# A change to a kernel

A Trainium2 kernel in raw Bass. Each change is traced through the code before it is run; then its result is given, and at the end why.

## The inputs

The reference program's inputs, by name, type and shape:

~~~text
x: float32 [32, 128, 2048]
cond_128: float32 [32, 128]
fside_S_0: float32 [128]
L0_cond_weight: float32 [128, 32, 9]
L0_cond_c_weight: float32 [128, 128]
L1_cond_W0: float32 [128, 128]
L1_cond_b0: float32 [128]
L1_cond_W1: float32 [128, 128]
L1_cond_b1: float32 [128]
L1_cond_W2: float32 [128, 8]
L1_cond_b2: float32 [8]
L1_cond_weight: float32 [8, 128, 128, 1]
L1_cond_bias_k: float32 [8, 128]
L2_cond_W0: float32 [128, 128]
L2_cond_b0: float32 [128]
L2_cond_W1: float32 [128, 128]
L2_cond_b1: float32 [128]
L2_cond_W2: float32 [128, 8]
L2_cond_b2: float32 [8]
L2_cond_weight: float32 [8, 128, 128, 1]
L2_cond_bias_k: float32 [8, 128]
L3_cond_weight: float32 [128, 32, 9]
L3_cond_c_weight: float32 [128, 128]
~~~

## The kernel

This version passes the check below. Parts that the changes do not touch are left out, as marked.

~~~python
from contextlib import ExitStack
import concourse.bass as bass
from concourse import mybir
F32 = mybir.dt.float32
F32R = mybir.dt.float32r
ALU = mybir.AluOpType
ACT = mybir.ActivationFunctionType
AX = mybir.AxisListType
N, C, L = 32, 128, 2048
G = 4
GC = C // G
TAPS, PAD = 9, 4
PH = C // GC
S = L // PH
BLK = 64
ROWS = S // BLK
ROW = (ROWS + 2) * BLK
PLAIN = 1
SHIFTS = TAPS + PH - 1
TURNS = 3 * SHIFTS
ORDER = [*range(PH, 2 * PH), *range(PH), *range(2 * PH, SHIFTS)]
# ... lines 22 to 27 stand in the diff
RELAY = G * DMA
SQ = 32
RUNS = 4
FINE = 5
ATT = 2 * K
BIAS = 2 * G + 1
MIXED = K + 1
SAMPLES = N // G
PLANED = 2
def conditioned_residual_kernel(nc, x, cond, side, conv0_w, ctx0_w, mix1, mix2, conv3_w, ctx3_w, out):
    ctx = ExitStack()
    with ctx:
        def sb(name, shape, dt=F32):
            return ctx.enter_context(nc.sbuf_tensor(name, shape, dt))
        def sem(name):
            return ctx.enter_context(nc.semaphore(name))
        x_in = [sb(f"x_in{i}", [C, L]) for i in range(2)]
        x_full = [sb(f"x_full{i}", [C, PH, ROW]) for i in range(2)]
        x_hi = [sb(f"x_hi{i}", [C, PH, ROW], F32R) for i in range(2)]
        x_lo = [sb(f"x_lo{i}", [C, PH, ROW], F32R) for i in range(2)]
        y_hi = sb("y_hi", [C, G, S], F32R)
# ... lines 49 to 54 stand in the diff
        taps_hi = [sb(f"taps_hi{l}", [C, SHIFTS, C], F32R) for l in range(2)]
        taps_lo = [sb(f"taps_lo{l}", [C, SHIFTS, C], F32R) for l in range(2)]
        mix1_w = sb("mix1_w", [C, K, C])
        mix2_wT = sb("mix2_wT", [C, K, C])
        mat1 = sb("mat1", [C, C])
        mat2T = sb("mat2T", [C, C])
        acc1 = sb("acc1", [C, C])
        acc2 = sb("acc2", [C, C])
        mat1_hi = sb("mat1_hi", [C, C], F32R)
        mat1_lo = sb("mat1_lo", [C, C], F32R)
        mat2T_parts = sb("mat2T_parts", [C, 2, C], F32R)
        prod_sum = sb("prod_sum", [C, C])
        prod = sb("prod", [C, 2, C], F32R)
        mix_w = [sb(f"mix_w{i}", [C, G, 2, C], F32R) for i in range(2)]
# ... lines 69 to 74 stand in the diff
        own_samples = sb("own_samples", [C, SAMPLES])
        o0, o1 = out_sb[0], out_sb[1]
        mlp_col = sb("mlp_col", [C, N + 5])
        side_col = mlp_col[:, N + 4:N + 5]
        condT = mlp_col[:, 0:N]
        taps_raw = [sb(f"taps_raw{l}", [C, TAPS, GC]) for l in range(2)]
        conv_in = [o0[:, 288 * l:288 * l + GC * TAPS].rearrange("o (c k) -> o c k", k=TAPS) for l in range(2)]
        columns = [o0[:, 576 + C * l:704 + C * l] for l in range(2)]
        of_group = sb("of_group", [C, G])
# ... lines 84 to 87 left out
        mlp_rows = out_planes[0:5, 0, 160:288]
# ... lines 89 to 107 left out
        ps = ctx.enter_context(nc.psum_tensor("ps", [C, 8, 512], F32))
# ... lines 109 to 124 left out
        taps_raw_step = [sem(f"taps_raw_step{l}") for l in range(2)]
# ... lines 126 to 139 left out
        bias_tab_done = sem("bias_tab_done")
# ... lines 141 to 169 left out
        conv0_done = sem("conv0_done")
# ... lines 171 to 176 left out
        prod_summed = sem("prod_summed")
# ... lines 178 to 181 left out
        first_lo = sem("first_lo")
        first_lo_pool = sem("first_lo_pool")
        mix_w_spread = [sem(f"mix_w_spread{i}") for i in range(2)]
        mix_done = sem("mix_done")
# ... lines 186 to 191 stand in the diff
        out_act = sem("out_act")
        out_dve = sem("out_dve")
        out_relaid = sem("out_relaid")
# ... lines 195 to 197 left out
        last_evac = [sem(f"last_evac{h}") for h in range(2)]
# ... lines 199 to 204 left out
        def wait(eng, s, value):
            if not isinstance(value, int) or value > 0:
                eng.wait_ge(s, value)
        class Step:
            def __init__(self, half, parity):
                self.half, self.parity, self.i = half, parity, 2 * half + parity
            def has(self, d):
                return not isinstance(self.half, int) or 0 <= self.i + d < N
            def at(self, i):
                return isinstance(self.half, int) and self.i == i
# ... lines 215 to 220 left out
        def bank(t, d):
            return G * t.par(d)
# ... lines 223 to 232 left out
        def half(h):
            return slice(h * S // 2, (h + 1) * S // 2)
        def rows_half(buf, h):
            return buf.rearrange("c p (a b) -> c p a b", a=ROWS)[:, :, :, h * BLK // 2:(h + 1) * BLK // 2]
        def x_half(buf, h):
            return buf[:, h * L // 2:(h + 1) * L // 2].rearrange("c (b a p) -> c p a b", p=PH, a=ROWS)
        def plain(t, d):
            return isinstance(t.half, int) and (t.i + d < PLAIN or t.i + d == N - 1)
        def home(t, d):
            return slice(1, S + 1) if plain(t, d) else slice(BLK, BLK + S)
        def edges(buf, above=slice(0, PH), below=slice(0, PH)):
            v = buf[:, :, :].rearrange("c p (a b) -> c p a b", b=BLK)
            return ((v[:, above, 0, 1:BLK], v[:, above, ROWS, 0:BLK - 1]),
                    (v[:, below, ROWS + 1, 0:BLK - 1], v[:, below, 1, 1:BLK]))
        def mixed(t, d):
# ... lines 248 to 253 stand in the diff
            return buf.rearrange("c (s p) -> c p s", p=PH) if plain(t, d) else \
                buf.rearrange("c (b a p) -> c p a b", p=PH, a=ROWS)
        def row_order(t, d, buf):
            return buf if plain(t, d) else buf.rearrange("c p (a b) -> c p a b", a=ROWS)
        z_last = (x_hi[0], x_lo[0])
        def z_home(t, d):
            return z_last if t.at(N - 1 - d) else (z_hi, z_lo)
        HALF = S // 2
        last_taps = x_in[0][:, 0:4 * HALF].rearrange("c (h g s) -> c h g s", h=2, g=2)
        last_mid = x_in[1][:, :].rearrange("c (h g s) -> c h g s", h=2, g=G)
        last_out = x_full[0][:, :, :].rearrange("c p s -> c (p s)")[:, 0:L].rearrange("c (h g s) -> c h g s", h=2, g=G)
        def blocks(mid):
            return mid.rearrange("c (p o b) -> c b o p", p=PH, o=SQ // PH)
        def columns_of(mid):
            return mid.rearrange("c (p r j) -> c j p r", p=PH, r=SQ)
        def positions(run):
            return run.rearrange("c (j s p) -> c j p s", s=SQ, p=PH)
# ... lines 271 to 278 stand in the diff
            return mix_w[0][rows(p), :, h, :].bitcast(F32), prod[:, h, :].bitcast(F32)
        def spreads(t, d):
            return RELAY * (t.pair(d) + t.par(d))
        @block.sync
        def _(sp):
            def load_x(t, d):
                b = t.i + d
                if isinstance(b, int) and b - 2 < PLANED:
                    wait(sp, x_lo_done, b - 1)
                else:
                    sp.wait_ge(x_planed, b - 1 - PLANED)
                sp.dma_start(x_in[t.par(d)][:, :], x[b]).then_inc(x_loaded[t.par(d)], DMA)
            def relay_out(t, d, phases=range(PH)):
                b = t.i + d
                sp.wait_ge(out_act, 2 * (b + 1))
# ... lines 294 to 300 stand in the diff
                sp.dma_start(out[b].rearrange("(g o) x -> o g x", g=G), out_sb[t.par(d)][:, :]).then_inc(out_stored[t.par(d)], DMA)
            def spread_first():
                sp.wait_ge(prod_hi_done, 1)
                for p in range(2):
                    sp.dma_start(*first_part(p, 0)).then_inc(first_hi, DMA)
                sp.wait_ge(prod_lo_done, 1)
                for p in range(2):
                    sp.dma_start(*first_part(p, 1)).then_inc(first_lo, DMA)
            def spread_mix_w(t, d):
                b = t.i + d
                sp.wait_ge(prod_hi_done, b + 1)
                sp.wait_ge(prod_lo_done, b + 1)
                wait(sp, mix_done, PH * (b - 1))
                for p in range(PH):
                    sp.dma_start(mix_w[t.par(d)][rows(p), :, :, :].rearrange("o g h z -> o g (h z)").bitcast(F32),
# ... lines 316 to 331 left out
            for l, m in enumerate((mix1, mix2)):
                sp.dma_start(mlp_w[l][0], m[0]).then_inc(hidden_w_in[0], DMA)
            sp.dma_start(mlp_rows[4:5, :], side.rearrange("(a c) -> a c", a=1)).then_inc(mlp_rows_in, DMA)
            for l, m in enumerate((mix1, mix2)):
                sp.dma_start(mlp_w[l][1], m[2]).then_inc(hidden_w_in[1], DMA)
            for l, w in enumerate((ctx0_w, ctx3_w)):
                sp.dma_start(ctx_in[l], w).then_inc(ctx_w_in[l], DMA)
            sp.dma_start(conv_in[1], conv3_w).then_inc(conv_w_in[1], DMA)
            sp.dma_start(mix2_in, mix2[6].rearrange("k o i -> o k i")).then_inc(mix2_arrived, DMA)
            sp.dma_start(mix1_w[:, :, :], mix1[6].rearrange("k o i -> o k i")).then_inc(mix1_arrived, DMA)
            sp.dma_start(x_in[1][:, :], x[1]).then_inc(x_loaded[1], DMA)
# ... lines 343 to 350 left out
            def store_group(h, g):
                if g >= 2:
                    sp.wait_ge(last_runs[h], g + 1)
                else:
                    sp.wait_ge(last_biased[h], g + 1)
# ... lines 356 to 363 left out
            sp.wait_ge(out_stored[0], DMA * (N // 2 - 1))
            sp.wait_ge(woven_stored, 2 * DMA)
            sp.wait_ge(out_stored[1], DMA * (N // 2 - 1 + 2 * G))
        @block.gpsimd
        def _(pool):
            def plane_x(t, d):
# ... lines 370 to 373 left out
                pool.wait_ge(conv0_done, G * (b - 1))
                x = x_full[t.par(d)]
                pool.tensor_copy(row_order(t, d, x[:, :, home(t, d)]), x_order(t, d, x_in[t.par(d)][:, :])).then_inc(x_planed, 1)
                if not plain(t, d):
                    pool.wait_ge(x_planed, b + 1 - PLANED)
                    for o, i in full_edges(x):
                        last = pool.tensor_copy(o, i)
                    last.then_inc(x_full_edged, 1)
            def weave_out(t, d):
                b = t.i + d
                pool.wait_ge(out_relaid, RELAY * (b + 1))
# ... lines 385 to 392 left out
            def first_planes(t, d):
# ... lines 394 to 396 left out
                for h in range(2):
# ... lines 398 to 402 left out
                    last = pool.tensor_copy(rows_half(x_full[t.par(d)][:, :, home(t, d)], h), x_half(x_in[t.par(d)], h))
                last.then_inc(x_planed, 1)
                pool.wait_ge(x_planed, 1)
                for o, i in full_edges(x_full[t.par(d)]):
                    last = pool.tensor_copy(o, i)
                last.then_inc(x_full_edged, 1)
# ... lines 409 to 419 left out
            for w in (taps_hi[0], taps_lo[0]):
                pool.memset(w[:, 0:PH - 1, :].bitcast(F32), 0.0).then_inc(taps_zeroed[0], 1)
                pool.memset(w[:, TAPS:SHIFTS, :].bitcast(F32), 0.0).then_inc(taps_zeroed[0], 1)
            for buf in x_hi + x_lo + [z_hi, z_lo]:
                pool.memset(buf[:, :, 0:S + 2:S + 1].bitcast(F32), 0.0).then_inc(halo_done, 1)
# ... lines 425 to 437 left out
            def end_rows(i):
                pool.wait_ge(conv0_done, G * (i + 1))
                for buf in (x_hi[i % 2], x_lo[i % 2]):
                    pool.memset(buf[:, :, S + 1:S + 2].bitcast(F32), 0.0).then_inc(plain_ends, 1)
                if i == N - 3:
                    pool.memset(x_full[i % 2][:, :, S + 1:S + 2], 0.0).then_inc(plain_ends, 1)
            def store_woven(h):
                pool.wait_ge(halves_woven, h + 1)
                pool.dma_start(out[N - 2, :, h * L // 2:(h + 1) * L // 2].rearrange("(g o) x -> o g x", g=G),
# ... lines 447 to 464 stand in the diff
                b, p = t.i + d, t.par(d)
                act.wait_ge(x_planed, b + 1 - PLANED)
                act.wait_ge(conv0_done, G * (b - 1))
                act.activation(x_hi[p][:, :, home(t, d)], x_full[p][:, :, home(t, d)], ACT.Copy).then_inc(x_hi_done, 1)
                if not plain(t, d):
                    act.wait_ge(x_hi_done, b + 1)
                    for o, i in split_edges(t, d, x_hi[p]):
                        last = act.activation(o, i.bitcast(F32), ACT.Copy)
                    last.then_inc(x_hi_edged, 1)
            def edges_low_x(t, d):
                b, p = t.i + d, t.par(d)
                act.wait_ge(x_lo_done, b + 1)
                for o, i in split_edges(t, d, x_lo[p]):
                    last = act.activation(o, i.bitcast(F32), ACT.Copy)
# ... lines 479 to 488 stand in the diff
            def high_x1():
                act.wait_ge(x1_planed, 2)
                act.activation(x_hi[1][:, :, BLK:BLK + S], x_full[1][:, :, BLK:BLK + S], ACT.Copy).then_inc(x_hi_done, 1)
                act.wait_ge(x_hi_done, 2)
                for o, i in edges(x_hi[1]):
                    last = act.activation(o, i.bitcast(F32), ACT.Copy)
                last.then_inc(x_hi_edged, 1)
            def high_y(t):
                b = t.i
                for g in range(G):
                    act.wait_ge(conv0_done, G * b + g + 1)
                    act.activation(y_hi[:, g, :], ps[:, bank(t, 0) + g, :], ACT.Identity,
                                   bias=bias_tab[:, b, g:g + 1]).then_inc(y_hi_done, 1)
            def high_z(t):
                b = t.i
                if t.at(0):
                    act.wait_ge(bias_tab_done, 3)
                for h in range(2):
                    act.wait_ge(mix_done, PH * b + 2 * h + 2)
                    k = bank(t, 0) + 2 * h
                    act.activation(z_home(t, 0)[0][:, 2 * h:2 * h + 2, home(t, 0)], ps[:, k:k + 2, :], ACT.Identity,
                                   bias=bias_tab[:, b, 2 * G:BIAS]).then_inc(z_hi_done, 1)
            def evac_out(t, d):
                b = t.i + d
                wait(act, out_relaid, RELAY * b)
                for g in range(2):
                    act.wait_ge(conv3_done, G * b + g + 1)
                    act.activation(out_taps[:, g, :], ps[:, bank(t, d) + g, :], ACT.Identity,
                                   bias=bias_tab[:, b, G + g:G + g + 1]).then_inc(out_act, 1)
            def taps_high(l, p):
                act.wait_ge(taps_zeroed[l], 4)
# ... lines 520 to 525 stand in the diff
            def gelus(m):
                act.wait_ge(hidden_psum, m + 1)
                act.wait_ge(mlp_cols_done, 1)
                for l in range(2):
                    o, h = hid[l][m], ps[:, 6, 64 + 32 * (2 * m + l):96 + 32 * (2 * m + l)]
                    if m == 1:
                        o = o.rearrange("c (a n) -> c a n", a=G)
                        h = h.rearrange("c (a n) -> c a n", a=1).to_broadcast([C, G, N])
                    act.activation(o, h, ACT.Gelu, bias=mlp_b[l][m]).then_inc(hidden_done, 1)
            def mix2_transposed(h):
                act.wait_ge(mix2T_psum, h + 1)
                act.activation(mix2_wT[:, 4 * h:4 * h + 4, :].rearrange("i k o -> i (k o)"), ps[:, 4 + h, :],
                               ACT.Copy).then_inc(mix2T_done, 1)
            def high_mats(t, d):
                b = t.i + d
                act.wait_ge(prod_done, G * b)
                for n, (hi, mat) in enumerate(((mat1_hi[:, :], mat1), (mat2T_parts[:, 0, :], mat2T))):
                    act.wait_ge(mats_step, 2 * K * b + 2 * (K - 1) + n + 1)
                    act.activation(hi, mat[:, :], ACT.Copy).then_inc(mats_hi_done, 1)
            def one(t):
                if fine(t, 1):
                    high_mats(t, 1)
                if t.has(0):
                    high_y(t)
# ... lines 550 to 555 stand in the diff
                    evac_out(t, -1)
                    if t.at(1):
                        high_z(t)
                    if not plain(t, 1):
# ... lines 560 to 562 left out
                    if not plain(t, 0):
                        edges_z(t)
            def relay_last():
                act.wait_ge(out_act, 2 * (N - 1))
# ... lines 567 to 583 stand in the diff
                    act.wait_ge(out_relaid, RELAY * (N - 1))
                    act.wait_ge(out_stored[0], DMA * (N // 2 - 1))
                act.activation(x_half(out_sb[0], h), rows_half(out_planes[:, :, :], h), ACT.Copy).then_inc(halves_woven, 1)
            def product_out(t, d):
                act.wait_ge(prod_lo_done, t.i + d)
                act.wait_ge(prod_done, G * (t.i + d + 1))
                act.activation(prod_sum[:, :], prod_at(t, d)[:, 0, :], ACT.Copy).then_inc(prod_summed, 1)
# ... lines 591 to 595 left out
                       .then_inc(mlp_rows_in, DMA)
            act.wait_ge(ident_step, 3)
            act.activation(soft[0:1, 56:57], ones[0:1, 0:1], ACT.Gelu).then_inc(gelu_tables, 1)
            act.wait_ge(fold_done, 1)
# ... lines 600 to 607 stand in the diff
                act.activation(own_samples[rows(r), :], ident[rows(r), at:at + SAMPLES], ACT.Copy).then_inc(own_done, 1)
            act.wait_ge(condT_psum, 1)
            act.activation(condT, ps[:, 6, 0:N], ACT.Copy).then_inc(condT_done, 1)
            for p in range(PH):
                taps_high(0, p)
            act.wait_ge(mlp_cols_psum, 1)
            act.activation(mlp_col[:, N:N + 5], ps[:, 6, N:N + 5], ACT.Copy).then_inc(mlp_cols_done, 1)
# ... lines 615 to 618 left out
            for l in range(2):
                act.activation(att_exp[:, l, :], ps[:, 6, 192 + K * l:192 + K * l + K], ACT.Exp,
                               bias=att_max[l], accum_out=att_sum[:, l:l + 1]).then_inc(exp_done, 1)
            act.wait_ge(ctxT_psum, 2)
            for l in range(2):
                act.activation(ctxT[l], ps[:, 7, 128 * l:128 * l + 128], ACT.Copy).then_inc(ctxT_done, 1)
# ... lines 625 to 627 left out
            act.activation(agg[:, :], ps[:, 6, 320:320 + N], ACT.Copy).then_inc(agg_done, 1)
# ... lines 629 to 631 left out
            for l in range(2):
                act.activation(bias_tab[:, :, G * l:G * l + G],
                               ps[:, 7, 128 * l:128 * l + 128].rearrange("c (g n) -> c n g", g=G), ACT.Copy)\
                   .then_inc(bias_tab_done, 1)
# ... lines 636 to 638 left out
            act.activation(bias_tab[:, 0:N, 2 * G], ps[:, 5, 0:N], ACT.Copy).then_inc(bias_tab_done, 1)
            act.wait_ge(bias_tab_done, 3)
# ... lines 641 to 647 left out
            for t in ALL[1:N]:
                one(t)
            relay_last()
            evac_last(0)
# ... lines 652 to 658 stand in the diff
        @block.vector
        def _(dve):
            def low_x(t, d):
                b, p = t.i + d, t.par(d)
                dve.wait_ge(x_hi_done, b + 1)
                dve.tensor_tensor(out=x_lo[p][:, :, home(t, d)], in0=x_full[p][:, :, home(t, d)],
                                  in1=x_hi[p][:, :, home(t, d)].bitcast(F32), op=ALU.subtract).then_inc(x_lo_done, 1)
            def low_direct(b, s, p, done=False):
                last = dve.tensor_tensor(out=x_lo[b][:, p, 1 + s.start:1 + s.stop], in0=planes(x_in[b], s)[:, p, :],
                                         in1=x_hi[b][:, p, 1 + s.start:1 + s.stop].bitcast(F32), op=ALU.subtract)
                if done:
                    last.then_inc(x_lo_done, 1)
# ... lines 671 to 678 left out
            def low_z(t):
                b = t.i
                for h in range(2):
                    dve.wait_ge(z_hi_done, 2 * b + h + 1)
                    k = bank(t, 0) + 2 * h
                    dve.scalar_tensor_tensor(out=z_home(t, 0)[1][:, 2 * h:2 * h + 2, home(t, 0)], in0=ps[:, k:k + 2, :],
                                             scalar=bias_tab[:, b, 2 * G:BIAS],
                                             in1=z_home(t, 0)[0][:, 2 * h:2 * h + 2, home(t, 0)].bitcast(F32),
                                             op0=ALU.add, op1=ALU.subtract).then_inc(z_lo_done, 1)
            def evac_out(t, d):
                b = t.i + d
                wait(dve, out_relaid, RELAY * b)
                for g in range(2, G):
                    dve.wait_ge(conv3_done, G * b + g + 1)
                    dve.tensor_scalar(out_taps[:, g, :], ps[:, bank(t, d) + g, :],
                                      bias_tab[:, b, G + g:G + g + 1], None, ALU.add).then_inc(out_dve, 1)
            def mix_matrices(t, d, steps=range(K)):
                b = t.i + d
                wait(dve, prod_done, G * b)
                for k in steps:
                    if t.at(-d):
                        dve.wait_ge(mix2T_done, 1 + k // 4)
                    for l, (w, mat, acc) in enumerate(((mix1_w, mat1, acc1), (mix2_wT, mat2T, acc2))):
# ... lines 702 to 709 left out
                        dve.scalar_tensor_tensor(out=o, in0=inputs[0], scalar=att_tab[:, b, K * l + k:K * l + k + 1],
                                                 in1=inputs[1], op0=ALU.mult, op1=ALU.add).then_inc(mats_step, 1)
# ... lines 712 to 719 left out
            def split_product(t, d):
# ... lines 721 to 729 left out
                if not t.at(1 - d):
                    dve.tensor_reduce(out=prod_sum[:, :], in_=prod_at(t, d).rearrange("m r (h z) -> m z h r", z=C), axis=AX.XY,
                                      op=ALU.add).then_inc(prod_summed, 1)
                dve.wait_ge(prod_summed, b + 1)
# ... lines 734 to 738 left out
            def turn_taps(l):
                dve.wait_ge(conv_w_in[l], DMA)
                dve.transpose(taps_raw[l][:, :, :], conv_in[l].rearrange("o c t -> o t c")).then_inc(taps_raw_step[l], 1)
                dve.wait_ge(fold_done, 1)
                dve.wait_ge(taps_raw_step[l], 1)
                dve.tensor_tensor(out=taps_raw[l][:, PAD, :], in0=taps_raw[l][:, PAD, :], in1=fold[:, :], op=ALU.add)\
                   .then_inc(taps_raw_step[l], 1)
            def taps_low(l, p):
                dve.wait_ge(taps_hi_done[l], p + 1)
                dve.tensor_tensor(out=phase_columns(taps_lo, l, p), in0=taps_raw[l][:, :, :],
                                  in1=phase_columns(taps_hi, l, p).bitcast(F32), op=ALU.subtract)\
                   .then_inc(taps_lo_done[l], 1)
            def one(t):
                if t.has(1):
# ... lines 753 to 755 left out
                if t.has(0):
                    low_y(t)
                if t.has(1):
                    split_product(t, 1)
# ... lines 760 to 765 stand in the diff
                    evac_out(t, -1)
# ... lines 767 to 772 stand in the diff
                        if g >= 2:
                            dve.wait_ge(last_evac[h], g - 1)
                        else:
                            dve.wait_ge(last_conv_done[h], g + 1)
                        taps = last_taps[:, h, g - 2, :] if g >= 2 else ps[:, last_bank(h) + g, 0:HALF]
                        dve.transpose(blocks(last_mid[:, h, g, :]), taps).then_inc(last_turned[h], 1)
                    for g in pair:
                        dve.wait_ge(last_turned[h], g + 1)
# ... lines 781 to 790 stand in the diff
                mix_matrices(t, 1)
                evac_out(t, -1)
                low_x(t, 1)
                low_z(t)
                split_product(t, 1)
            def ctx_columns(l):
                dve.scalar_tensor_tensor(
                    out=ctx_cols[l],
                    in0=ps[:, 7, 256 + N * l:256 + N * l + N].rearrange("c (a n) -> c a n", a=1).to_broadcast([C, G, N]),
                    scalar=side_col,
                    in1=of_group[:, :].rearrange("c (g a) -> c g a", a=1).to_broadcast([C, G, N]),
                    op0=ALU.add, op1=ALU.mult).then_inc(ctx_cols_done, 1)
# ... lines 803 to 806 left out
            dve.tensor_reduce(out=of_group[:, :], in_=ident[:, :].rearrange("c (g o) -> c g o", g=G), axis=AX.X,
                              op=ALU.add).then_inc(of_group_done, 1)
            for w in (taps_hi[1], taps_lo[1]):
                dve.memset(w[:, 0:PH - 1, :].bitcast(F32), 0.0).then_inc(taps_zeroed[1], 1)
                dve.memset(w[:, TAPS:SHIFTS, :].bitcast(F32), 0.0).then_inc(taps_zeroed[1], 1)
            turn_taps(0)
            dve.wait_ge(halo_done, HALOS)
            for h in range(2):
                dve.wait_ge(x0_halves[h], DMA)
                last = dve.tensor_copy(x_hi[0][:, :, 1 + half(h).start:1 + half(h).stop], planes(x_in[0], half(h)))
            last.then_inc(x_hi_done, 1)
# ... lines 818 to 864 left out
            dve.wait_ge(bias_tab_done, 3)
# ... lines 866 to 880 left out
        def _(pe):
            def conv_turns(first_bank, l, hi, lo, done, turns, step):
                for n in turns:
                    k, d = n // SHIFTS, ORDER[n % SHIFTS]
                    w, a = ((taps_hi[l], hi), (taps_lo[l], hi), (taps_hi[l], lo))[k]
                    c = step * (d // PH)
                    for g in range(G):
                        tile = pe.matmul(ps[:, first_bank + g, :], w[rows(g), d, :],
# ... lines 889 to 910 stand in the diff
                hi, lo, full = x_hi[t.par(0)], x_lo[t.par(0)], x_full[t.par(0)]
                step = 1 if plain(t, 0) else BLK
                near, far = WHOLE[:PH], WHOLE[PH:]
                pe.wait_ge(x_hi_done, b + 1)
                if t.at(N - 1):
# ... lines 916 to 935 stand in the diff
                    pe.wait_ge(x_hi_done, b + 1)
                    wait(pe, out_act, 2 * (b - 1))
                    wait(pe, out_dve, 2 * (b - 1))
                for low in (False, True):
                    part = [n for n in turns if (n >= 2 * SHIFTS) == low]
# ... lines 941 to 945 left out
                    conv_turns(bank(t, 0), 0, *x, conv0_done, inside, 1 if plain(t, 0) else BLK)
                    if across:
                        if t.at(PLAIN):
                            pe.wait_ge(far_zeroed, FAR)
                        pe.wait_ge(x_lo_edged if low else x_hi_edged, b + 1 - PLAIN)
                        conv_turns(bank(t, 0), 0, *x, conv0_done, across, BLK)
            def conv3(t, d, turns=range(TURNS)):
                b = t.i + d
                if turns[0] == 0:
                    pe.wait_ge(z_lo_done, 2 * (b + 1))
                    if not plain(t, d):
                        if t.at(PLAIN - d):
                            pe.wait_ge(far_zeroed, FAR)
                        pe.wait_ge(z_edged, b + 1 - PLAIN)
                    if t.at(1):
                        pe.wait_ge(taps_hi_done[1], PH)
                    if t.at(1) or t.at(2):
                        pe.wait_ge(prod_summed, b + 2)
                conv_turns(bank(t, d), 1, z_hi, z_lo, conv3_done, turns, 1 if plain(t, d) else BLK)
            def last_conv(h):
# ... lines 966 to 977 stand in the diff
                                         a[rows(g), d % PH, s:s + HALF], start=(n == 0), stop=(n == TURNS - 1))
                        if n == TURNS - 1:
                            tile.then_inc(last_conv_done[h], 1)
            def product(t, d):
                b = t.i + d
                pe.wait_ge(mats_step, 2 * K * (b + 1))
                at = prod_at(t, d)
                if t.at(-d) or t.at(1 - d):
                    if t.at(1 - d):
                        pe.wait_ge(z_lo_done, 1)
                    pe.matmul(at[:, 0, :], mat1[:, :], mat2T[:, :], start=True, stop=True).then_inc(prod_done, G)
                elif not fine(t, d):
                    if t.at(2 - d):
                        pe.wait_ge(z_lo_done, 2 * b)
                    else:
                        pe.wait_ge(y_lo_done, G * b)
                    for r in range(G):
                        pe.matmul(at[:, r, :], mat1[rows(r), :], mat2T[rows(r), :], start=True, stop=True)\
                          .then_inc(prod_done, 1)
                else:
                    pe.wait_ge(mats_lo_done, 2 * (b - FINE + 1))
                    pe.wait_ge(y_lo_done, G * b)
                    for n, w in enumerate((mat1_hi, mat1_lo)):
                        for r in range(G):
                            part = pe.matmul(at[:, r, :], w[rows(r), :], mat2T_parts[rows(r), :, :].rearrange("m h z -> m (h z)"),
                                             start=(n == 0), stop=(n == 1))
                            if n == 1:
                                part.then_inc(prod_done, 1)
            def mix(t):
                b, w = t.i, mix_w[t.par(0)]
                pe.wait_ge(y_lo_done, G * (b + 1))
                terms = [(g, h, a) for g in range(G) for h, a in ((0, y_hi), (0, y_lo), (1, y_hi))]
                if t.at(0):
                    terms.sort(key=lambda term: term[1])
                    pe.wait_ge(first_hi, 3 * DMA)
                    pe.wait_ge(first_hi_pool, DMA)
                else:
                    pe.wait_ge(mix_w_spread[t.par(0)], spreads(t, 0))
                if t.has(1) and not (t.at(0) or t.at(1)):
                    pe.wait_ge(prod_summed, b + 2)
                for n, (g, h, a) in enumerate(terms):
                    if t.at(0) and n == 2 * G:
                        pe.wait_ge(first_lo, 2 * DMA)
                        pe.wait_ge(first_lo_pool, 2 * DMA)
                    for p in range(PH):
                        tile = pe.matmul(ps[:, bank(t, 0) + p, :], w[rows(p), g, h, :], a[rows(p), g, :],
# ... lines 1024 to 1031 stand in the diff
                elif t.has(0) and not t.at(1):
                    conv0_mixed(t)
                if t.at(1):
                    conv3(t, -1, range(SHIFTS))
# ... lines 1036 to 1052 stand in the diff
                pe.wait_ge(att_tab_done, 1)
                for k in range(4):
                    last = pe.transpose(ps[:, 4 + h, 128 * k:128 * k + 128], mix2_in[:, 4 * h + k, :], ident[:, :])
                last.then_inc(mix2T_psum, 1)
            def mixed_bias(k):
# ... lines 1058 to 1063 left out
                last = pe.matmul(ps[:, 5, 0:N], w, a, start=(k == 0), stop=(k == MIXED - 1))
                if k == MIXED - 1:
                    last.then_inc(mixed_psum, 1)
            def contexts():
                pe.wait_ge(ctxT_done, 2)
                pe.wait_ge(att_tab_done, 1)
                for l in range(2):
                    last = pe.matmul(ps[:, 7, 256 + N * l:256 + N * l + N], ctxT[l], condT, start=True, stop=True)
                last.then_inc(ctx_psum, 1)
            def conv_biases():
                pe.wait_ge(ctx_cols_done, 2)
                pe.wait_ge(columns_done, 2)
                for l in range(2):
                    last = pe.matmul(ps[:, 7, 128 * l:128 * l + 128], columns[l],
                                     ctx_cols[l].rearrange("c g n -> c (g n)"), start=True, stop=True)
                last.then_inc(bias_psum, 1)
            def hidden(m):
# ... lines 1081 to 1085 left out
                for l in range(2):
                    at = 64 + 32 * (2 * m + l)
                    last = pe.matmul(ps[:, 6, at:at + 32], mlp_w[l][m], condT if m == 0 else hid[l][0],
                                     start=True, stop=True)
                last.then_inc(hidden_psum, 1)
            def logits():
# ... lines 1092 to 1097 left out
                for l in range(2):
                    last = pe.matmul(o, hid[l][1], key_pair[:, K * l:K * l + ATT], start=False, stop=(l == 1))
                last.then_inc(logits_psum, 1)
# ... lines 1101 to 1109 left out
            zero, first = Step(0, 0), Step(0, 1)
# ... lines 1111 to 1125 left out
            for l in range(2):
                pe.wait_ge(ctx_w_in[l], DMA)
                last = pe.transpose(ps[:, 7, 128 * l:128 * l + 128], ctx_in[l], ident[:, :])
            last.then_inc(ctxT_psum, 2)
# ... lines 1130 to 1148 left out
            pe.wait_ge(bias_tab_done, 3)
            pe.wait_ge(prod_summed, 1)
# ... lines 1151 to 1187 left out
~~~

## The check

Each version is built for the chip and then run in the instruction-level simulator with its race detector on. The run must end, and the outputs must be finite and agree with the reference within bounds. A version can fail by a data race, a semaphore race, a deadlock, NaN or inf, wrong values, a read of memory that it has not written, or a refusal by the build. The simulator fills memory that was never written with NaN and refuses most reads of bytes that still belong to an earlier tile.

## Change 1, to the kernel above

~~~diff
--- before.py
+++ after.py
@@ -22,6 +22,7 @@
 WHOLE = [*range(PH, 2 * PH), PH - 1, 2 * PH]
 PARTIAL = PH - 1
 FIRST_MIXED = 2
+FIRST_FULL_Z = 1
 K = 8
 D = 128
 DMA = 16
@@ -49,6 +50,7 @@
         y_lo = sb("y_lo", [C, G, S], F32R)
         z_hi = sb("z_hi", [C, PH, ROW], F32R)
         z_lo = sb("z_lo", [C, PH, ROW], F32R)
+        z_full = sb("z_full", [C, PH, ROW])
         out_taps = sb("out_taps", [C, G, S])
         out_planes = sb("out_planes", [C, PH, S])
         out_sb = [sb(f"out_sb{i}", [C, L]) for i in range(2)]
@@ -69,6 +71,7 @@
         att_tab = sb("att_tab", [C, N, ATT])
         agg = sb("agg", [C, N])
         bias_tab = sb("bias_tab", [C, N, BIAS])
+        bias_last = sb("bias_last", [C, G])
         ident = sb("ident", [C, C])
         fold = sb("fold", [C, GC])
         ones = sb("ones", [C, C])
@@ -186,6 +189,12 @@
         z_hi_done = sem("z_hi_done")
         z_lo_done = sem("z_lo_done")
         z_edged = sem("z_edged")
+        z_full_done = sem("z_full_done")
+        z_full_edged = sem("z_full_edged")
+        bias_last_in = sem("bias_last_in")
+        last_taps_zeroed = sem("last_taps_zeroed")
+        last_taps_hi_done = sem("last_taps_hi_done")
+        last_taps_lo_done = sem("last_taps_lo_done")
         plain_ends = sem("plain_ends")
         far_zeroed = sem("far_zeroed")
         conv3_done = sem("conv3_done")
@@ -248,6 +257,8 @@
             return not isinstance(t.half, int) or t.i + d >= FIRST_MIXED
         def split_edges(t, d, buf):
             return edges(buf, slice(PH - 1, PH), slice(0, 1)) if mixed(t, d) else edges(buf)
+        def full_z(t, d):
+            return not isinstance(t.half, int) or FIRST_FULL_Z <= t.i + d < N - 1
         def full_edges(buf):
             return edges(buf, slice(0, PARTIAL), slice(1, PH))
         def x_order(t, d, buf):
@@ -271,8 +282,9 @@
         def last_bank(h):
             return G * (1 - h)
         def phase_columns(w, l, p):
-            view = w[l][:, p:p + TAPS, :]
-            return view[:, :, GC * p:GC * p + GC] if l == 0 else view[:, :, p:C:PH]
+            return w[l][:, p:p + TAPS, GC * p:GC * p + GC]
+        def last_columns(w, p):
+            return w[0][:, p:p + TAPS, p:C:PH]
         def rows(r):
             return slice(GC * r, GC * r + GC)
         def first_part(p, h):
@@ -294,7 +306,7 @@
                 sp.wait_ge(out_dve, 2 * (b + 1))
                 wait(sp, out_woven, b)
                 for p in phases:
-                    sp.dma_start(out_planes[:, p, :], out_taps[p:C:PH, :, :]).then_inc(out_relaid, DMA)
+                    sp.dma_start(out_planes[:, p, :], out_taps[rows(p), :, :]).then_inc(out_relaid, DMA)
             def store(t, d):
                 b = t.i + d
                 sp.wait_ge(out_woven, b + 1)
@@ -447,18 +459,29 @@
                                out_sb[0][:, h * L // 2:(h + 1) * L // 2]).then_inc(woven_stored, DMA)
             for buf in x_hi + x_lo + [z_hi, z_lo]:
                 pool.memset(buf[:, :, ROW - 1:ROW].bitcast(F32), 0.0).then_inc(far_zeroed, 1)
-            for buf in x_full:
+            for buf in x_full + [z_full]:
                 pool.memset(buf[:, :, 0:ROW:ROW - 1], 0.0).then_inc(far_zeroed, 1)
             spread_first()
             first_planes(ALL[1], 1)
+            def bias_for_last():
+                pool.wait_ge(bias_tab_done, 3)
+                for p in range(PH):
+                    pool.dma_start(bias_last[p:C:PH, :], bias_tab[rows(p), N - 1, G:2 * G]).then_inc(bias_last_in, DMA)
+            def zero_last_taps():
+                pool.wait_ge(conv0_done, G * N)
+                for w in (taps_hi[0], taps_lo[0]):
+                    pool.memset(w[:, :, :].bitcast(F32), 0.0).then_inc(last_taps_zeroed, 1)
             for t in ALL[2:N]:
                 if t.i >= N - 2:
                     end_rows(t.i - 1)
+                if t.i == N // 2:
+                    bias_for_last()
                 one(t)
+            zero_last_taps()
             store_woven(0)
             store_woven(1)
         HALOS = 6
-        FAR = 8
+        FAR = 9
         @block.scalar
         def _(act):
             def high_x(t, d):
@@ -479,10 +502,23 @@
                 last.then_inc(x_lo_edged, 1)
             def edges_z(t):
                 for z, done in ((z_hi, z_hi_done), (z_lo, z_lo_done)):
+                    if z is z_lo and full_z(t, 0):
+                        whole_z(t)
                     act.wait_ge(done, 2 * (t.i + 1))
-                    for o, i in edges(z):
+                    for o, i in (edges(z, slice(PH - 1, PH), slice(0, 1)) if full_z(t, 0) else edges(z)):
                         last = act.activation(o, i.bitcast(F32), ACT.Copy)
                 last.then_inc(z_edged, 1)
+            def whole_z(t):
+                b = t.i
+                for h in range(2):
+                    act.wait_ge(mix_done, PH * b + 2 * h + 2)
+                    k = bank(t, 0) + 2 * h
+                    act.activation(z_full[:, 2 * h:2 * h + 2, home(t, 0)], ps[:, k:k + 2, :], ACT.Identity,
+                                   bias=bias_tab[:, b, 2 * G:BIAS]).then_inc(z_full_done, 1)
+                act.wait_ge(z_full_done, 2 * (b + 1 - FIRST_FULL_Z))
+                for o, i in full_edges(z_full):
+                    last = act.activation(o, i, ACT.Copy)
+                last.then_inc(z_full_edged, 1)
             def plane_x1(h):
                 act.wait_ge(x_loaded[1], DMA)
                 act.activation(rows_half(x_full[1][:, :, BLK:BLK + S], h), x_half(x_in[1], h), ACT.Copy).then_inc(x1_planed, 1)
@@ -520,6 +556,10 @@
                 act.wait_ge(taps_raw_step[l], 2)
                 act.activation(phase_columns(taps_hi, l, p), taps_raw[l][:, :, :], ACT.Copy)\
                    .then_inc(taps_hi_done[l], 1)
+            def last_taps_high():
+                act.wait_ge(last_taps_zeroed, 2)
+                for p in range(PH):
+                    act.activation(last_columns(taps_hi, p), taps_raw[1][:, :, :], ACT.Copy).then_inc(last_taps_hi_done, 1)
             def spread_first():
                 act.wait_ge(prod_hi_done, 1)
                 act.dma_start(*first_part(2, 0)).then_inc(first_hi, DMA)
@@ -550,6 +590,7 @@
                 if t.has(1):
                     high_x(t, 1)
                 if t.at(N - 1):
+                    last_taps_high()
                     high_z(t)
                     evac_out(t, -1)
                 else:
@@ -567,17 +608,18 @@
                 act.wait_ge(out_dve, 2 * (N - 1))
                 act.wait_ge(out_woven, N - 2)
                 for p in range(2, PH):
-                    act.dma_start(out_planes[:, p, :], out_taps[p:C:PH, :, :]).then_inc(out_relaid, DMA)
+                    act.dma_start(out_planes[:, p, :], out_taps[rows(p), :, :]).then_inc(out_relaid, DMA)
             def evac_last(h):
+                act.wait_ge(bias_last_in, PH * DMA)
                 for g in range(2, G):
                     act.wait_ge(last_conv_done[h], g + 1)
                     act.activation(last_taps[:, h, g - 2, :], ps[:, last_bank(h) + g, 0:HALF], ACT.Identity,
-                                   bias=bias_tab[:, N - 1, G + g:G + g + 1]).then_inc(last_evac[h], 1)
-            def bias_last():
+                                   bias=bias_last[:, g:g + 1]).then_inc(last_evac[h], 1)
+            def bias_second_half():
                 for g in range(2):
                     act.wait_ge(last_runs[1], g + 1)
                     o = last_out[:, 1, g, :]
-                    act.activation(o, o, ACT.Identity, bias=bias_tab[:, N - 1, G + g:G + g + 1])\
+                    act.activation(o, o, ACT.Identity, bias=bias_last[:, g:g + 1])\
                        .then_inc(last_biased[1], 1)
             def weave_half(h):
                 if h == 0:
@@ -600,8 +642,8 @@
             act.activation(columns[0].rearrange("c (p o) -> c p o", p=PH),
                            fold[:, :].rearrange("c (a o) -> c a o", a=1).to_broadcast([C, PH, GC]), ACT.Copy)\
                 .then_inc(columns_done, 1)
-            act.activation(columns[1].rearrange("c (o p) -> c o p", p=PH),
-                           fold[:, :].rearrange("c (o a) -> c o a", a=1).to_broadcast([C, GC, PH]), ACT.Copy)\
+            act.activation(columns[1].rearrange("c (p o) -> c p o", p=PH),
+                           fold[:, :].rearrange("c (a o) -> c a o", a=1).to_broadcast([C, PH, GC]), ACT.Copy)\
                 .then_inc(columns_done, 1)
             for r in range(G):
                 at = (GC + SAMPLES) * r
@@ -652,7 +694,7 @@
             weave_half(0)
             weave_half(1)
             evac_last(1)
-            bias_last()
+            bias_second_half()
             act.wait_ge(last_runs[1], G)
             act.dma_start(out[N - 1, rows(G - 1), L // 2:L].rearrange("o (i x) -> o i x", i=RUNS), last_out[:, 1, G - 1, :])\
                .then_inc(out_stored[1], DMA)
@@ -760,6 +802,7 @@
                 if t.has(1) and not t.at(2):
                     low_x(t, 1)
                 if t.at(N - 1):
+                    last_taps_low()
                     low_z(t)
                     evac_out(t, -1)
                 else:
@@ -767,6 +810,13 @@
                     if t.at(2):
                         low_x(t, 1)
                     low_z(t)
+            def last_taps_low():
+                dve.wait_ge(last_taps_zeroed, 2)
+                for p in range(PH):
+                    dve.wait_ge(last_taps_hi_done, p + 1)
+                    dve.tensor_tensor(out=last_columns(taps_lo, p), in0=taps_raw[1][:, :, :],
+                                      in1=last_columns(taps_hi, p).bitcast(F32), op=ALU.subtract)\
+                       .then_inc(last_taps_lo_done, 1)
             def turn_last(h):
                 for pair in (range(2), range(2, G)):
                     for g in pair:
@@ -781,10 +831,11 @@
                         dve.transpose(positions(last_out[:, h, g, :]), columns_of(last_mid[:, h, g, :]))\
                            .then_inc(last_runs[h], 1)
             def bias_first_half():
+                dve.wait_ge(bias_last_in, PH * DMA)
                 for g in range(2):
                     dve.wait_ge(last_runs[0], g + 1)
                     o = last_out[:, 0, g, :]
-                    dve.tensor_scalar(o, o, bias_tab[:, N - 1, G + g:G + g + 1], None, ALU.add)\
+                    dve.tensor_scalar(o, o, bias_last[:, g:g + 1], None, ALU.add)\
                        .then_inc(last_biased[0], 1)
             def second(t):
                 low_y(t)
@@ -889,22 +940,25 @@
                                          a[rows(g), d % PH, c:c + S], start=(n == 0), stop=(n == TURNS - 1))
                         if n == TURNS - 1:
                             tile.then_inc(done, 1)
-            def whole_turns(first_bank, l, hi, lo, turns, step, first):
+            def whole_turns(first_bank, l, hi, lo, turns, step, first=False, done=None):
                 for k, d in turns:
                     w, a = ((taps_hi[l], hi), (taps_lo[l], hi), (taps_hi[l], lo))[k]
                     c = step * (d // PH)
                     for g in range(G):
-                        pe.matmul(ps[:, first_bank + g, :], w[rows(g), d, :], a[rows(g), d % PH, c:c + S],
-                                  start=(first and (k, d) == turns[0]), stop=False)
-            def partial_turns(first_bank, l, full, done, step):
+                        tile = pe.matmul(ps[:, first_bank + g, :], w[rows(g), d, :], a[rows(g), d % PH, c:c + S],
+                                         start=(first and (k, d) == turns[0]), stop=(done is not None and (k, d) == turns[-1]))
+                        if done is not None and (k, d) == turns[-1]:
+                            tile.then_inc(done, 1)
+            def partial_turns(first_bank, l, full, step, first=False, done=None):
                 for n in range(PARTIAL):
                     for g in range(G):
                         for p in range(PH):
                             d = n if p <= n else n + TAPS
                             c = step * (d // PH)
                             tile = pe.matmul(ps[rows(p), first_bank + g, :], taps_raw[l][rows(g), d - p, :],
-                                             full[rows(g), d % PH, c:c + S], start=False, stop=(n == PARTIAL - 1))
-                        if n == PARTIAL - 1:
+                                             full[rows(g), d % PH, c:c + S], start=(first and n == 0),
+                                             stop=(done is not None and n == PARTIAL - 1))
+                        if done is not None and n == PARTIAL - 1:
                             tile.then_inc(done, 1)
             def conv0_mixed(t, middle=None):
                 b = t.i
@@ -916,20 +970,34 @@
                     pe.wait_ge(plain_ends, 3)
                 wait(pe, out_act, 2 * (b - 1))
                 wait(pe, out_dve, 2 * (b - 1))
-                whole_turns(bank(t, 0), 0, hi, lo, [(k, d) for k in range(2) for d in near], step, True)
+                whole_turns(bank(t, 0), 0, hi, lo, [(k, d) for k in range(2) for d in near], step, first=True)
                 if not plain(t, 0):
                     pe.wait_ge(x_hi_edged, b + 1 - PLAIN)
-                whole_turns(bank(t, 0), 0, hi, lo, [(k, d) for k in range(2) for d in far], step, False)
+                whole_turns(bank(t, 0), 0, hi, lo, [(k, d) for k in range(2) for d in far], step)
                 if not plain(t, 0):
                     pe.wait_ge(x_full_edged, b + 1 - PLANED)
                 pe.wait_ge(x_lo_done, b + 1)
-                whole_turns(bank(t, 0), 0, hi, lo, [(2, d) for d in near], step, False)
+                whole_turns(bank(t, 0), 0, hi, lo, [(2, d) for d in near], step)
                 if not plain(t, 0):
                     pe.wait_ge(x_lo_edged, b + 1 - PLAIN)
-                whole_turns(bank(t, 0), 0, hi, lo, [(2, d) for d in far], step, False)
+                pe.wait_ge(z_lo_done, 2 * b)
+                pe.wait_ge(z_full_edged, b - FIRST_FULL_Z)
+                if t.at(2):
+                    pe.wait_ge(taps_raw_step[1], 2)
+                whole_turns(bank(t, 0), 0, hi, lo, [(2, d) for d in far], step)
                 if middle:
                     middle()
-                partial_turns(bank(t, 0), 0, full, conv0_done, step)
+                partial_turns(bank(t, 0), 0, full, step, done=conv0_done)
+            def conv3_mixed(t, turns, middle):
+                b = t.i - 1
+                order = [(k, d) for k in range(2) for d in WHOLE] + [(2, d) for d in WHOLE]
+                if t.at(2):
+                    pe.wait_ge(prod_summed, b + 2)
+                partial_turns(bank(t, -1), 1, z_full, BLK, first=True)
+                pe.wait_ge(z_edged, b + 1 - PLAIN)
+                whole_turns(bank(t, -1), 1, z_hi, z_lo, order[:turns], BLK)
+                middle()
+                whole_turns(bank(t, -1), 1, z_hi, z_lo, order[turns:], BLK, done=conv3_done)
             def conv0(t, turns=range(TURNS)):
                 b = t.i
                 if turns[0] == 0:
@@ -966,12 +1034,14 @@
                 if h == 0:
                     pe.wait_ge(z_lo_done, 2 * N)
                     pe.wait_ge(plain_ends, 5)
+                    pe.wait_ge(last_taps_hi_done, PH)
+                    pe.wait_ge(last_taps_lo_done, PH)
                 else:
                     pe.wait_ge(out_act, 2 * (N - 1))
                     pe.wait_ge(out_dve, 2 * (N - 1))
                 for n in range(TURNS):
                     k, d = n // SHIFTS, n % SHIFTS
-                    w, a = ((taps_hi[1], z_last[0]), (taps_lo[1], z_last[0]), (taps_hi[1], z_last[1]))[k]
+                    w, a = ((taps_hi[0], z_last[0]), (taps_lo[0], z_last[0]), (taps_hi[0], z_last[1]))[k]
                     s = d // PH + HALF * h
                     for g in range(G):
                         tile = pe.matmul(ps[:, last_bank(h) + g, 0:HALF], w[rows(g), d, :],
@@ -1024,8 +1094,7 @@
                                          start=(n == 0), stop=(n == 3 * G - 1))
                         if n == 3 * G - 1:
                             tile.then_inc(mix_done, 1)
-            MID = TURNS // 2
-            LATER = 20
+            LATER = 4
             def one(t):
                 if t.at(2):
                     conv0_mixed(t, lambda: product(t, 0))
@@ -1036,17 +1105,10 @@
                     pe.wait_ge(taps_lo_done[1], PH)
                     conv3(t, -1, range(SHIFTS, TURNS))
                     mix(t)
-                    return
-                mid = MID + 4 if t.at(2) else MID if t.at(N - 1) else LATER
-                if t.has(-1):
-                    conv3(t, -1, range(mid))
-                if t.has(1):
-                    product(t, 1)
-                if t.at(N - 1):
-                    mix(t)
-                if t.has(-1):
-                    conv3(t, -1, range(mid, TURNS))
-                if t.has(0) and not t.at(N - 1):
+                elif t.at(N - 1):
+                    conv3_mixed(t, LATER, lambda: mix(t))
+                else:
+                    conv3_mixed(t, LATER, lambda: product(t, 1))
                     mix(t)
             def mix2_transposes(h):
                 pe.wait_ge(mix2_arrived, DMA)
~~~

### Trace

1. Hunks in order:
- `FIRST_FULL_Z = 1`.
- New `z_full` [C, 4, 640] and `bias_last` [C, 4].
- Six new semaphores.
- `full_z`.
- `phase_columns` becomes blocked for both layers; `last_columns` is the interleaved form, over `w[0]`.
- The SP relay reads `out_taps[rows(p)]`.
- Pool: `z_full` ends memset, `bias_for_last` DMAs, `zero_last_taps`, and FAR 8 to 9.
- ACT: `whole_z` inside `edges_z`, `last_taps_high`, the last relay, `bias_last` operands, and `columns[1]` blocked.
- DVE: `last_taps_low` and a `bias_last` operand.
- PE: `whole_turns` gains `done` and `partial_turns` gains `first`; new waits in `conv0_mixed`; new `conv3_mixed`; `last_conv` reads the layer-0 tap buffers; `one` is rewritten with LATER = 4.

2. Space per partition, in bytes.
- x_in 16384; x_full, x_hi and x_lo 61440; y 16384; z_hi and z_lo 20480; z_full 10240. Subtotal 124928.
- out_taps and out_planes 16384; out_sb 16384; taps 24576. Subtotal 182272.
- mix1_w and mix2_wT 8192; four mats 2048; mat parts 2048; prod_sum and prod 1536; mix_w 8192. Subtotal 204288.
- att_tab 2048; agg 128; bias_tab 1152; bias_last 16; ident, fold and ones 1152; own_samples and mlp_col 180; taps_raw 2304; of_group 16. Total 211284.

The Trainium skill's SBUF page gives about 208 KiB usable. That leaves about 1,500 bytes for whatever lines 84-87 and 89-107 allocate. Printed small buffers there are often views (`conv_in`, `columns`, `mlp_rows`). The exact total cannot be formed, so a tight risk remains, with no refusal shown.

3. Is the blocked layout consistent for layer 1? `phase_columns` puts phase p, channel o at column 32p+o. `columns[1]` in `(p o)` order makes the bias partition 32p+o as well. The relay source `out_taps[rows(p), :, :]` walks o, then g, into 128 partitions 4o+g, as the old `p:C:PH` did. Both relays (SP, and ACT for phases 2 and 3) were changed. Consistent.

4. Last image: `last_columns` puts (p, o) at column 4o+p, which the unchanged turning needs. `bias_last[p:C:PH, :]` receives `bias_tab[rows(p), N - 1, G:2 * G]`, so row 4o+p gets row 32p+o, shape [32, 4] on both sides. Four DMAs add 64 in total; ACT and DVE each wait for `PH * DMA` = 64. Pool waits `bias_tab_done` 3, the sum of the two table writes and the mixed column. Closed. The old function `bias_last` was renamed, so the buffer name is not shadowed.

5. Reuse of `taps_hi[0]` and `taps_lo[0]`. Pool waits `conv0_done >= G * N` = 128; that count comes from the final partial matmuls of image 31. The skill's TensorE page says matmuls complete in program order, so every earlier read of those taps is finished. The two memsets raise `last_taps_zeroed` to 2. ACT waits 2 and writes four column sets, giving `last_taps_hi_done` 4. DVE waits 2 and then p+1, and writes low parts, also 4. PE waits both at 4 before `last_conv(0)`. The source `taps_raw[1]` is its own buffer, finished early. Rows outside each nine-tap window stay zero. Closed.

6. Can those waits deadlock? At t=31 PE runs conv0(31), then conv3 for image 30 up to `mix(31)`. ACT does high_y(31), then waits on Pool. Pool's loop must finish first: does its last trip need ACT's later `relay_last`? `relay_last` waits `out_woven` N-2, and image N-2 is woven by ACT's `weave_half`, so Pool's weaving ends at image 29. Line 385 onward and Pool's `one` are left out, but the printed counts fit. DVE's low_y precedes its new wait, so `mix(31)` gets its inputs. No cycle found.

7. z_full contents. Home columns 64..575 come from `whole_z`, in two activations of two banks each. `full_edges` fills phases 0..2 above and 1..3 below. `partial_turns` reads d=0..2 at c=0 (phases 0..2, columns 0..511) and d=9..11 at c=128 (phases 1..3, columns 128..639). Columns 0 and 639 are the Pool memset. FAR is 6+2+1 = 9; the PE wait at `t.at(PLAIN)` in conv0 precedes conv3_mixed at t=2. No unwritten byte is read.

8. z_hi and z_lo now have edges only for phase 3 above and phase 0 below. `order` uses WHOLE = 4..7, 3, 8: d=3 reads phase 3 at c=0, d=8 reads phase 0 at c=128. That matches. The partial taps for n, p are n when p <= n, else n+9, with tap index d-p inside 0..8; these are exactly the shifts outside WHOLE.

9. Accumulation. In `partial_turns` with first=True, n=0 starts each `ps[rows(p), bank+g]` once. That is one bank × quadrant per start, so by the PSUM page no start clears another's bits. Later whole matmuls use start=False and write all four quadrants, all already set over 512 columns. For fixed g the row tile maps to its own bank, so row tiles do not share a bank. `done` fires only at (2, 8), G increments per image.

10. Bank overwrite. conv3_mixed at t overwrites the banks holding z of image t-1. Before it, conv0_mixed waits `z_lo_done >= 2*b` and `z_full_edged >= b - 1`. At t=2: 4 and 1. At t=16: 32 and 15. At t=31: 62 and 30; `full_z` covers images 1..30, so 30 is reachable. At t=2 `product(t, 0)` follows those waits and `prod_summed >= 3` precedes the partial turns. `z_edged >= t - 1` counts images 1..t-1. The waits need mix(t-1), earlier on PE. Closed.

11. Does `whole_z(t)` overwrite z_full while it is read? It waits `mix_done` for t, and mix(t) is after all of conv3(t-1) for t up to 30. For 31 no whole_z runs. Closed.

12. Does ACT `whole_z` meet DVE `low_z` in a PSUM bank? Both read `ps[:, k:k + 2, :]`; `whole_z` precedes the wait on `z_lo_done`, so no semaphore orders these two reads. The PSUM page warns that even read against read collides on hardware. In time: `low_z` half 0 starts when `high_z` half 0 ends and runs beside `high_z` half 1. ACT then copies two z_hi edges before reading half 0, while DVE is likely on half 1; ACT reaches half 1 a bank pair later. They tend to stay apart, but that is timing. As memory accesses, two reads make no data race. It stays the open risk.

13. Remaining order. At t<31 the middle is `product(t, 1)` into unseen `prod_at`; its y wait is satisfied by conv0(t) and mix still waits `prod_summed`. `taps_raw_step[1] >= 2` covers the new PE read of `taps_raw[1]` at t=2. DVE's `last_taps_low` is defined before any call.

14. Layouts, counts, lifetimes and accumulation agree. The riskiest new access is the single z_full with its bank reads, closed by `pe.wait_ge(z_full_edged, b - FIRST_FULL_Z)`. What is left is the unordered read pair of step 12 and the narrow space of step 2, neither shown to fail. The forecast is a pass.

Verdict before the run: it passes the check (chance of passing: 77 in 100).

### Result

The version failed with a data race.

~~~text
PsumBankConflict: PSUM bank conflict (core 0): Activation READ(ps) and the earlier DVE READ(ps) both use PSUM bank 4, partitions 0-31, and nothing orders them: the earlier instruction is DVE instruction #106 and engine Activation is only synchronized with DVE instructions through #105.
Prior Instruction I-2722 : DVE TensorScalarPtr wait:S[z_hi_done]>=3 out=[dt.float32r@z_lo_set+64:[[2560, 128], [640, 2], [1, 512]]] in=[dt.float32@ps_set+2048:[[4096, 128], [1, 1024]], dt.float32@bias_tab_set+17:[[288, 128], [1, 1]], dt.float32@z_hi_set+64:[[2560, 128], [640, 2], [1, 512]]] op0=AluOpType.add reverse0=False op1=AluOpType.subtract reverse1=False apply_transpose=False is_tensor_scalar_addr=False is_scalar_tensor_tensor=True is_tensor_tensor_scan=False negate_second_output=False  update:S[z_lo_done]++1
Current Instruction I-1186 : ACT Activation wait:S[mix_done]>=6 out=[dt.float32@z_full_set+64:[[2560, 128], [640, 2], [1, 512]]] in=[dt.float32@ps_set+2048:[[4096, 128], [1, 1024]], dt.float32@bias_tab_set+17:[[288, 128], [1, 1]], 1, 0] func=ActivationFunctionType.Identity  update:S[z_full_done]++1
~~~

## Trying a fix

Step 12 found this fault. The DVE `z_hi_done` 3 and ACT `mix_done` 6 waits are image 1, half 0: `low_z` and `whole_z` both read from bank 4; ACT is synchronized only through #105, not #106. Each `whole_z` read must follow the same half's `z_lo_done` increment.

~~~diff
--- before.py
+++ after.py
@@ -514,4 +514,5 @@
                     act.wait_ge(mix_done, PH * b + 2 * h + 2)
                     k = bank(t, 0) + 2 * h
+                    act.wait_ge(z_lo_done, 2 * b + h + 1)
                     act.activation(z_full[:, 2 * h:2 * h + 2, home(t, 0)], ps[:, k:k + 2, :], ACT.Identity,
                                    bias=bias_tab[:, b, 2 * G:BIAS]).then_inc(z_full_done, 1)
~~~

For image 1 the halves wait for 3 and 4, so each ACT read follows the DVE read of its two banks. `low_z` needs `z_hi_done`, never `z_full_done`, and `edges_z` already waited for both `z_lo_done` counts right after `whole_z`, so no new cycle appears. No space is added. The remaining risk is a second fault in the last-image taps, the bias DMAs or a left-out line that this conflict hid. Chance of passing: 84 in 100.

The patched version passed the check.

The run confirms that each `whole_z` read now follows the `low_z` read of the same half, and no further fault shows; the patched version was not run on a chip. The patch cures the fault. It gives up the freedom of ACT's second read of a bank pair to run beside DVE's. The `mix_done` wait kept in `whole_z` is now implied by the new one. No other printed place needs mending.

## Why change 1 failed

The deciding rule comes from the message: two engines may not use one bank and partition group unordered. The PSUM page agrees, counting two reads. Before the change `z_hi_done` put `low_z` after ACT's only read of the half, in `high_z`.

A run on the chip could go wrong: by that page colliding reads end it with status 1004 and mostly return wrong data. Whether they would overlap there was not tested.

The trace in hindsight. Step 12 found the exact pair and the missing order, then dismissed it: "As memory accesses, two reads make no data race." The check names data races without saying that a PSUM bank conflict counts as one, but the result files this conflict under that name, and the PSUM page cited in that same step includes reads against reads. The estimate that the engines "tend to stay apart" was timing, not an order. Step 14 then carried the pair as a residual risk and named `pe.wait_ge(z_full_edged, b - FIRST_FULL_Z)` as the closing line, which orders PE after ACT and says nothing about DVE against ACT.

Step 2's narrow space total did not cause a failure: the simulator ran, and the patched version, which adds no buffer, passed.

To carry over. When a change adds an access to a PSUM bank, find the waits that order it against every other engine's access to the same bank and 32-partition group, reads included; waiting on the PE producer alone does not order two readers on different engines.
